# A change to a kernel

A Trainium2 kernel in raw Bass. Each change is traced through the code before it is run; then its result is given, and at the end why.

## The kernel

This version passes the check below.

~~~python
from contextlib import ExitStack
import concourse.bass as bass
from concourse import mybir
def conditional_residual_mlps(
    nc: bass.Bass,
    x: bass.AP,
    language: bass.AP,
    kind: bass.AP,
    W1: bass.AP,
    b1: bass.AP,
    W2: bass.AP,
    b2: bass.AP,
    gamma: bass.AP,
    beta: bass.AP,
    expert_wi: bass.AP,
    expert_wo: bass.AP,
    share_wi: bass.AP,
    share_wo: bass.AP,
    gate_vecs: bass.AP,
    gate_w1: bass.AP,
    gate_w2: bass.AP,
    out: bass.AP,
):
    f32 = mybir.dt.float32
    f32r = mybir.dt.float32r
    i32 = mybir.dt.int32
    ALU = mybir.AluOpType
    ACT = mybir.ActivationFunctionType
    AX = mybir.AxisListType
    B, S, D = x.shape
    L, _, A = W1.shape
    E, _, F = expert_wi.shape
    SH = share_wi.shape[0]
    T = gate_vecs.shape[0]
    G = SH + 1
    P = 128
    HB = P // A
    NH = B // HB
    HT = HB * S
    FC = F // P
    M = SH + E
    EPS = 1e-5
    assert S == P and D == P and HT == 512 and E == T + 1 and NH == 2 and FC == 4
    ALL, PARTS = None, (0, 1)
    EXTRA, BASE, PR = 2, B, B // 2
    SLOTS = EXTRA + BASE
    RUNS = ([("shared", 0, m, ALL) for m in range(SH)]
            + [("extra", x) for x in range(EXTRA)] + [("base", k) for k in range(BASE)]
            + [("shared", 1, m, part) for part in PARTS for m in range(SH)])
    SETS, RING = SH + SLOTS, M - SH
    UNITS = [(r, c) for r in range(len(RUNS)) for c in range(FC)]
    FIRST_SLOT, END_SLOT = SH, SH + SLOTS
    LAST = len(RUNS) - 1
    GATE_RUN = LAST - SH
    WARM, WARM_A = 8, 2
    NBUF = 3
    AHEAD = NBUF - 1
    PAIR = 2
    PAIRS = B // PAIR
    GATES = [END_SLOT * FC + 5, (GATE_RUN + 1) * FC + 1]
    BY_POOL = (0, 1)
    LAST_BY_ACT = (HB, HB + 1)
    MIXTURE_AT = [[(4 + i, i % G, b) for b in (2, 3) for i in range(G * (b - 2), G * (b - 1))],
                  [(4, 0, HB), (5, 0, HB + 1), (6, 1, HB), (7, 1, HB + 1), (9, 2, HB), (10, 2, HB + 1)]]
    HIGH_AT = {3: [(2, 0)], 4: [(2, 1)], 7: [(3, 0)], 8: [(3, 1)], 9: [(4, 0)], 10: [(4, 1)], 11: [(5, 0)], 12: [(5, 1)]}
    for w in range(SH + 3, SETS):
        HIGH_AT.update({(w - 3) * FC + 1: [(w, 0)], (w - 3) * FC + 3: [(w, 1)]})
    RESULTS = {16: 1, 18: 0}
    ctx = ExitStack()
    with ctx:
        def sb(name, shape, dt=f32):
            return ctx.enter_context(nc.sbuf_tensor(name, shape, dt))
        def sem(name):
            return ctx.enter_context(nc.semaphore(name))
        x_in = sb("x_in", [P, B, D])
        lang_p = sb("lang_p", [P, B], i32)
        kind_p = sb("kind_p", [P, B], i32)
        W1s = sb("W1s", [P, B, A])
        W2s = sb("W2s", [P, NH, D])
        b1_l = sb("b1_l", [L, HB, A])
        par_l = sb("par_l", [L, 3, D])
        gv = sb("gv", [P, T, E])
        gw1 = sb("gw1", [P, G, D])
        gw2 = sb("gw2", [P, G])
        w_raw = sb("w_raw", [P, 2, M, F])
        ident = sb("ident", [P, P])
        ones = sb("ones", [P, P])
        lang_no = sb("lang_no", [L, 1])
        one = sb("one", [1, 2])
        lang_f = sb("lang_f", [L, B])
        onehot = sb("onehot", [L, B])
        cols_c = sb("cols_c", [P, 3, B])
        warm = sb("warm", [P, HT], mybir.dt.bfloat16)
        xT = sb("xT", [P, B * S])
        hbd = sb("hbd", [P, NH, HT])
        xT_beta = sb("xT_beta", [P, B * S])
        z = sb("z", [P, B, D])
        stats = sb("stats", [P, B, 6])
        mv = sb("mv", [P, B, 2])
        minus_half = sb("minus_half", [P, PAIR])
        ve = sb("ve", [P, B])
        rstd = sb("rstd", [P, B])
        x1T = sb("x1T", [P, B * S])
        x1hl = sb("x1hl", [P, B, 2, S], f32r)
        xs = sb("xs", [P, B, 2, S], f32r)
        xe = sb("xe", [P, EXTRA, 2, S], f32r)
        wh = sb("wh", [P, 2, M, F], f32r)
        wl = sb("wl", [P, 2, M, F], f32r)
        hh = sb("hh", [P, NBUF, HT], f32r)
        hl = sb("hl", [P, NBUF, HT], f32r)
        mix = sb("mix", [P, G, B * S])
        gq = sb("gq", [P, T, E])
        gm = sb("gm", [P, T])
        gs = sb("gs", [P, T])
        kind_f = sb("kind_f", [P, B])
        seq_no = sb("seq_no", [P, B])
        key = sb("key", [P, B])
        sq = sb("sq", [P, B, B])
        sq2 = sb("sq2", [P, B, B])
        rank = sb("rank", [P, B])
        ts = sb("ts", [P, PR, 2])
        pd = sb("pd", [P, PR])
        tri = sb("tri", [P, PR, PR])
        before = sb("before", [P, PR])
        xr = sb("xr", [P, EXTRA, PR])
        xm = sb("xm", [P, EXTRA, PR])
        xu = sb("xu", [P, EXTRA, PR])
        xw = sb("xw", [P, EXTRA, PR])
        N_TAB = 2 * B + 2 * EXTRA
        tab = sb("tab", [P, N_TAB])
        tab_i = sb("tab_i", [P, N_TAB], i32)
        code = sb("code", [P, 2 * B + EXTRA * PR])
        picked = sb("picked", [P, 2 * T, 2 * B + EXTRA * PR])
        wslot = sb("wslot", [P, 2 * B + EXTRA * PR])
        es = sb("es", [P, B, S])
        ex = sb("ex", [P, EXTRA, S])
        gprod = sb("gprod", [P, NH, HB, G])
        gmax = sb("gmax", [P, NH, HB])
        ge = sb("ge", [P, NH, HB, G])
        gsum = sb("gsum", [P, NH, HB])
        grec = sb("grec", [P, NH, HB])
        g = sb("g", [P, NH, HB, G])
        prod = sb("prod", [P, G, S])
        prod2 = sb("prod2", [P, G // 2, S])
        prod1 = sb("prod1", [P, PAIR, S])
        comb = sb("comb", [P, B, S])
        last = sb("last", [P, HB, S])
        o_sb = sb("o_sb", [P, B, D])
        bank = [ctx.enter_context(nc.psum_tensor(f"bank{n}", [P, 512], f32)) for n in range(8)]
        h_ps = bank[0:NBUF]
        b1_ps = bank[1]
        cols_ps = bank[0]
        acc = bank[3:5]
        xt_ps = [bank[5], bank[3]]
        w1_ps = bank[6]
        y_ps = [bank[7], bank[5]]
        zt_ps = [bank[1:3], [bank[6], bank[5]]]
        gh_ps = bank[6]
        gl_ps = gh_ps[:, P:]
        last_acc = bank[7]
        t_ps = [bank[5], bank[5], bank[0], bank[1]]
        s_lang, s_kind, s_b1in, s_par, s_gv, s_gate = (
            sem(n) for n in ("s_lang", "s_kind", "s_b1in", "s_par", "s_gv", "s_gate"))
        s_x = [sem(f"s_x_half{h}") for h in range(NH)]
        s_w1 = [sem(f"s_w1_half{h}") for h in range(NH)]
        s_w2 = [sem(f"s_w2_half{h}") for h in range(NH)]
        s_wi = [sem(f"s_wi{w}") for w in range(SETS)]
        s_wo = [sem(f"s_wo{w}") for w in range(SETS)]
        s_ident = sem("s_ident")
        s_gb = sem("s_gb")
        s_ones = sem("s_ones")
        s_langno = sem("s_langno")
        s_zero = sem("s_zero")
        s_onehot = sem("s_onehot")
        s_warm = sem("s_warm")
        s_one = sem("s_one")
        s_cols = sem("s_cols")
        s_colsc = sem("s_colsc")
        s_xt = sem("s_xt")
        s_xtc = sem("s_xtc")
        s_h0 = sem("s_h0")
        s_h0a = [sem(f"s_h0a{h}") for h in range(NH)]
        s_y = sem("s_y")
        s_xb = sem("s_xb")
        s_stat = sem("s_stat")
        s_mv = sem("s_mv")
        s_rstd = sem("s_rstd")
        s_z = sem("s_z")
        s_zt = sem("s_zt")
        s_x1 = sem("s_x1")
        s_x1h = sem("s_x1h")
        s_x1l = sem("s_x1l")
        s_wh = [sem(f"s_wh{w}") for w in range(SETS)]
        s_wl = [sem(f"s_wl{w}") for w in range(SETS)]
        s_mm1 = sem("s_mm1")
        s_hh = sem("s_hh")
        s_hl = sem("s_hl")
        s_mm2 = sem("s_mm2")
        s_out = sem("s_out")
        s_gvq = sem("s_gvq")
        s_gve = sem("s_gve")
        s_gvp = sem("s_gvp")
        s_seqno = sem("s_seqno")
        s_tab = sem("s_tab")
        s_wslot = sem("s_wslot")
        s_xs = [sem(f"s_xs_pair{p}") for p in range(PR)]
        s_xe = sem("s_xe")
        s_es_base = sem("s_es_base")
        s_es = sem("s_es")
        s_ret = sem("s_ret")
        s_ga = sem("s_ga")
        s_gp = sem("s_gp")
        s_gl = sem("s_gl")
        s_gd = sem("s_gd")
        s_ge = sem("s_ge")
        s_g = sem("s_g")
        s_comb = sem("s_comb")
        s_ot = sem("s_ot")
        s_o = sem("s_o")
        s_store = sem("s_store")
        s_last = sem("s_last")
        s_part = sem("s_part")
        s_dve = sem("s_dve")
        s_pool = sem("s_pool")
        def half(h):
            return slice(h * HB, (h + 1) * HB)
        def cols(h):
            return slice(h * HT, (h + 1) * HT)
        def seq(b):
            return slice(b * S, (b + 1) * S)
        def pair(n):
            return slice(n * PAIR * S, (n + 1) * PAIR * S)
        def on_all(row):
            return row.rearrange("(a b) -> a b", a=1).to_broadcast([P, B])
        READS = [2 if run[0] == "base" else 1 for run in RUNS]
        def reads_until(r):
            return sum(READS[:r + 1])
        def set_of(r):
            return RUNS[r][2] if RUNS[r][0] == "shared" else r - FIRST_SLOT + SH
        def buf(w):
            return w if w < SH else SH + (w - SH) % RING
        def freed(w):
            return (FIRST_SLOT + w - SH - RING + 1) * FC
        def tokens(row, part):
            if part is ALL:
                return row
            n = S // len(PARTS)
            return row.rearrange("p (s t) -> p s t", t=S)[:, :, part * n:(part + 1) * n]
        def packed(row, r):
            run = RUNS[r]
            if run[0] == "shared":
                return row if run[3] is ALL else row[:, 0:HT // len(PARTS)].rearrange("p (s t) -> p s t", s=HB)
            return row[:, 0:S] if run[0] == "extra" else row[:, 0:2 * S].rearrange("p (s t) -> p s t", s=2)
        def x_of(r, lo):
            run = RUNS[r]
            if run[0] == "extra":
                return xe[:, run[1], lo, :]
            if run[0] == "base":
                return xs[:, run[1] // 2 * 2:run[1] // 2 * 2 + 2, lo, :]
            _, h, m, part = run
            n = S // len(PARTS)
            return x1hl[:, half(h), lo, slice(0, S) if part is ALL else slice(part * n, (part + 1) * n)]
        def acc_of(r):
            if RUNS[r][0] != "shared":
                return packed(acc[r % 2][:, :], r)
            _, h, m, part = RUNS[r]
            return tokens((last_acc if part is not ALL and m == SH - 1 else acc[r % 2])[:, :], part)
        results = list(RESULTS.values()) + list(range(len(RESULTS), PAIRS))
        block = ctx.enter_context(nc.Block())
        def load_adapters(engine, h, js):
            langs = []
            for j in js:
                lang = engine.value_load(lang_p[0:1, h * HB + j:h * HB + j + 1], min_val=0, max_val=L - 1)
                engine.dma_start(W1s[:, h * HB + j, :],
                                 W1[bass.ds(lang, 1), :, :].rearrange("l d a -> (l d) a")).then_inc(s_w1[h], 16)
                langs.append(lang)
            for j, lang in zip(js, langs):
                engine.dma_start(W2s[A * j:A * j + A, h, :],
                                 W2[bass.ds(lang, 1), :, :].rearrange("l a d -> (l a) d")).then_inc(s_w2[h], 16)
        @block.sync
        def _(sp):
            sp.dma_start(lang_p[:, :], on_all(language)).then_inc(s_lang, 16)
            sp.dma_start(x_in[:, half(0), :], x[half(0), :, :].rearrange("b s d -> s b d")).then_inc(s_x[0], 16)
            sp.dma_start(kind_p[:, :], on_all(kind)).then_inc(s_kind, 16)
            def load_wi(w, src):
                if w >= SH + RING:
                    sp.wait_ge(s_wl[w - RING], 2)
                sp.dma_start(w_raw[:, 0, buf(w), :], src).then_inc(s_wi[w], 16)
            def load_wo(w, src):
                sp.dma_start(w_raw[:, 1, buf(w), :].rearrange("p (c d) -> p c d", d=D),
                             src.rearrange("(c p) d -> p c d", p=P)).then_inc(s_wo[w], 16)
            def table(n, top):
                return sp.value_load(tab_i[0:1, n:n + 1], min_val=0, max_val=top)
            def load_slot(k):
                e = table(2 * B + k if k < EXTRA else B + k - EXTRA, E - 1)
                load_wi(SH + k, expert_wi[bass.ds(e, 1), :, :].rearrange("e d f -> (e d) f"))
                load_wo(SH + k, expert_wo[bass.ds(e, 1), :, :].rearrange("e f d -> (e f) d"))
            def put_back(p, order):
                sp.wait_ge(s_es, p + 1)
                for i in range(2):
                    sp.dma_start(mix[:, 0, :].rearrange("p (b s) -> p b s", s=S)[:, bass.ds(order[2 * p + i], 1), :],
                                 es[:, 2 * p + i:2 * p + i + 1, :]).then_inc(s_ret, 16)
            load_wi(0, share_wi[0, :, :])
            sp.wait_ge(s_lang, 16)
            load_adapters(sp, 0, (0, 1))
            load_adapters(sp, 1, range(HB))
            load_wo(0, share_wo[0, :, :])
            for m in range(1, SH):
                load_wi(m, share_wi[m, :, :])
                load_wo(m, share_wo[m, :, :])
            sp.wait_ge(s_tab, 1)
            order = [table(n, B - 1) for n in range(B)]
            sp.wait_ge(s_tab, 2)
            extras = [table(2 * B + EXTRA + k, B - 1) for k in range(EXTRA)]
            for k in range(RING):
                load_slot(k)
            sp.dma_start(gw1[:, :, :], gate_w1.rearrange("(i p) d -> p i d", p=P)).then_inc(s_gate, 16)
            sp.dma_start(gw2[:, :], gate_w2).then_inc(s_gate, 16)
            sp.wait_ge(s_x1h, PAIRS)
            sp.wait_ge(s_x1l, PAIRS)
            for k, b in enumerate(extras):
                sp.dma_start(xe[:, k:k + 1, :, :].bitcast(f32), x1hl[:, :, :, :].bitcast(f32)[:, bass.ds(b, 1), :, :]).then_inc(s_xe, 16)
            for n, b in enumerate(order):
                sp.dma_start(xs[:, n:n + 1, :, :].bitcast(f32), x1hl[:, :, :, :].bitcast(f32)[:, bass.ds(b, 1), :, :]).then_inc(s_xs[n // 2], 16)
            for k in range(RING, SLOTS):
                load_slot(k)
            for p in range(PR):
                put_back(p, order)
            for i, n in enumerate(list(RESULTS.values()) + list(range(len(RESULTS), PAIRS))):
                b = slice(n * PAIR, (n + 1) * PAIR)
                sp.wait_ge(s_o, i + 1)
                sp.dma_start(out[b, :, :].rearrange("b s d -> s b d"), o_sb[:, b, :]).then_inc(s_store, 16)
            sp.wait_ge(s_store, 16 * PAIRS)
        @block.gpsimd
        def _(pool):
            chain = [0]
            def link(ins):
                chain[0] += 1
                ins.then_inc(s_pool, 1)
                pool.wait_ge(s_pool, chain[0])
            nc.gpsimd.iota(lang_no[:, :], pattern=[[0, 1]], base=0, channel_multiplier=1,
                           allow_small_or_imprecise_dtypes=True).then_inc(s_langno, 1)
            nc.gpsimd.iota(seq_no[:, :], pattern=[[1, B]], base=0, channel_multiplier=0,
                           allow_small_or_imprecise_dtypes=True).then_inc(s_seqno, 1)
            link(nc.gpsimd.memset(ident[:, :], 0.0))
            nc.gpsimd.affine_select(out=ident[:, :], in_=ident[:, :], compare_op=ALU.not_equal, fill=1.0,
                                    base=0, pattern=[[-1, P]], channel_multiplier=1).then_inc(s_ident, 1)
            pool.dma_start(par_l[:, 1, :], gamma).then_inc(s_gb, 16)
            pool.dma_start(par_l[:, 2, :], beta).then_inc(s_gb, 16)
            pool.dma_start(gv[:, :, :].rearrange("p t e -> p (t e)"),
                           gate_vecs.rearrange("(o t) e -> o (t e)", o=1).to_broadcast([P, T * E])).then_inc(s_gv, 16)
            link(nc.gpsimd.memset(minus_half[:, :], -0.5))
            def inverse_deviation(n):
                pool.wait_ge(s_mv, PAIR * (n + 1))
                b = slice(n * PAIR, (n + 1) * PAIR)
                link(nc.gpsimd.tensor_scalar(ve[:, b], mv[:, b, 1], EPS, None, ALU.add))
                nc.gpsimd.tensor_tensor(rstd[:, b], ve[:, b], minus_half[:, :], ALU.pow).then_inc(s_rstd, 1)
            def weights_low(w, ks=(0, 1)):
                for k in ks:
                    pool.wait_ge(s_wh[w], k + 1)
                    nc.gpsimd.tensor_tensor(wl[:, k, buf(w), :], w_raw[:, k, buf(w), :],
                                            wh[:, k, buf(w), :].bitcast(f32), ALU.subtract).then_inc(s_wl[w], 1)
            inverse_deviation(0)
            inverse_deviation(1)
            inverse_deviation(2)
            inverse_deviation(3)
            weights_low(1, (1,))
            weights_low(2)
            for w in range(SH, SETS):
                weights_low(w)
            pool.wait_ge(s_g, 1)
            for b in BY_POOL:
                link(nc.gpsimd.tensor_tensor(prod[:, :, :], mix[:, :, seq(b)],
                                             g[:, 0, b, :].unsqueeze(2).to_broadcast([P, G, S]), ALU.mult))
                link(nc.gpsimd.tensor_tensor(prod2[:, :, :], prod[:, 0:2, :], prod[:, 2:4, :], ALU.add))
                link(nc.gpsimd.tensor_tensor(prod1[:, 0, :], prod2[:, 0, :], prod2[:, 1, :], ALU.add))
                nc.gpsimd.tensor_tensor(comb[:, b, :], prod1[:, 0, :], x1T[:, seq(b)], ALU.add).then_inc(s_part, 1)
            pool.wait_ge(s_g, 2)
            n, b, j = PAIRS - 1, slice(B - PAIR, B), slice(HB - PAIR, HB)
            pool.wait_ge(s_out, reads_until(LAST - 2))
            link(nc.gpsimd.tensor_tensor(prod[:, :, :].rearrange("p (i b) s -> p i b s", i=2),
                                         mix[:, 0:2, pair(n)].rearrange("p i (b s) -> p i b s", s=S),
                                         g[:, 1, j, 0:2].rearrange("p b i -> p i b").unsqueeze(3)
                                         .to_broadcast([P, 2, PAIR, S]), ALU.mult))
            link(nc.gpsimd.tensor_tensor(prod2[:, :, :], prod[:, 0:2, :], prod[:, 2:4, :], ALU.add))
            link(nc.gpsimd.tensor_tensor(prod1[:, :, :], prod2[:, :, :],
                                         x1T[:, pair(n)].rearrange("p (b s) -> p b s", s=S), ALU.add))
            pool.wait_ge(s_out, reads_until(LAST - 1))
            link(nc.gpsimd.tensor_tensor(prod[:, 0:2, :], mix[:, 2, pair(n)].rearrange("p (b s) -> p b s", s=S),
                                         g[:, 1, j, 2:3].to_broadcast([P, PAIR, S]), ALU.mult))
            nc.gpsimd.tensor_tensor(comb[:, b, :], prod1[:, :, :], prod[:, 0:2, :], ALU.add).then_inc(s_part, 1)
        @block.scalar
        def _(act):
            act.wait_ge(s_one, 1)
            nc.scalar.activation(one[:, 1:2], one[:, 0:1], ACT.Exp)
            act.dma_start(b1_l[:, :, :], b1.rearrange("l (r a) -> l r a", r=1).to_broadcast([L, HB, A])).then_inc(s_b1in, 16)
            act.dma_start(par_l[:, 0, :], b2).then_inc(s_par, 16)
            act.wait_ge(s_lang, 16)
            load_adapters(act, 0, (2, 3))
            act.dma_start(x_in[:, half(1), :], x[half(1), :, :].rearrange("b s d -> s b d")).then_inc(s_x[1], 16)
            def add_beta(h, js=range(HB)):
                act.wait_ge(s_colsc, 2)
                act.wait_ge(s_xtc, h + 1)
                for b in (h * HB + j for j in js):
                    nc.scalar.activation(xT_beta[:, seq(b)], xT[:, seq(b)], ACT.Identity,
                                         bias=cols_c[:, 2, b:b + 1]).then_inc(s_xb, 1)
            def adapter_relu(h, js):
                act.wait_ge(s_h0, h + 1)
                act.wait_ge(s_colsc, 1)
                act.wait_ge(s_zero, 1)
                for j in js:
                    rows = slice(A * j, A * j + A)
                    nc.scalar.activation(hbd[rows, h, seq(j)], w1_ps[rows, seq(j)], ACT.Relu,
                                         bias=cols_c[rows, 0, h * HB + j:h * HB + j + 1]).then_inc(s_h0a[h], 1)
            def x1_high(n):
                act.wait_ge(s_x1, n + 1)
                nc.scalar.activation(x1hl[:, n * PAIR:(n + 1) * PAIR, 0, :],
                                     x1T[:, pair(n)].rearrange("p (b s) -> p b s", s=S), ACT.Copy).then_inc(s_x1h, 1)
            def weights_high(w, k):
                act.wait_ge((s_wi, s_wo)[k][w], 16)
                if w >= SH + RING:
                    act.wait_ge(s_mm2, freed(w))
                nc.scalar.activation(wh[:, k, buf(w), :], w_raw[:, k, buf(w), :], ACT.Copy).then_inc(s_wh[w], 1)
            def hidden_high(u):
                act.wait_ge(s_mm1, u + 1)
                if u >= NBUF:
                    act.wait_ge(s_mm2, u - NBUF + 1)
                r = UNITS[u][0]
                nc.scalar.activation(packed(hh[:, u % NBUF, :], r), packed(h_ps[u % NBUF][:, :], r),
                                     ACT.Relu).then_inc(s_hh, 1)
            def shared_output(r):
                _, h, m, part = RUNS[r]
                act.wait_ge(s_mm2, (r + 1) * FC)
                act.wait_ge(s_out, reads_until(r - 1)) if r else None
                dst, src = tokens(mix[:, 1 + m, cols(h)], part), acc_of(r)
                if r == GATE_RUN:
                    dst, src = dst[:, :, 0], src[:, :, 0]
                nc.scalar.activation(dst, src, ACT.Copy).then_inc(s_out, 1)
            def gate_exp(h):
                act.wait_ge(s_gd, h + 1)
                nc.scalar.activation(ge[:, h, :, :], ge[:, h, :, :], ACT.Exp).then_inc(s_ge, 1)
            def last_term(b):
                nc.scalar.activation(last[:, b - HB, :], last_acc[:, seq(b - HB)], ACT.Copy,
                                     scale=g[:, 1, b - HB, G - 1:G]).then_inc(s_last, 1)
            def result(n):
                act.wait_ge(s_ot, results.index(n) + 1)
                nc.scalar.activation(o_sb[:, n * PAIR:(n + 1) * PAIR, :].rearrange("p b d -> p (b d)"),
                                     t_ps[n][:, 0:PAIR * S], ACT.Copy).then_inc(s_o, 1)
            weights_high(0, 0)
            adapter_relu(0, (0, 1))
            add_beta(0)
            act.wait_ge(s_gvq, 1)
            nc.scalar.activation(gq[:, :, :], gq[:, :, :], ACT.Exp).then_inc(s_gve, 1)
            act.wait_ge(s_xt, 2)
            nc.scalar.activation(xT[:, cols(1)], xt_ps[1][:, :], ACT.Copy).then_inc(s_xtc, 1)
            adapter_relu(1, range(HB))
            x1_high(0)
            x1_high(1)
            weights_high(0, 1)
            weights_high(1, 0)
            for u, (r, c) in enumerate(UNITS):
                hidden_high(u)
                if u == 0:
                    weights_high(1, 1)
                if u in (2, 3):
                    add_beta(1, (2 * u - 4, 2 * u - 3))
                if u in (5, 6):
                    x1_high(u - 3)
                for w, k in HIGH_AT.get(u, ()):
                    weights_high(w, k)
                if r and RUNS[r - 1][0] == "shared" and c == (2 if r <= FIRST_SLOT else 1):
                    shared_output(r - 1)
                for h in range(NH):
                    if u == GATES[h] + 3:
                        gate_exp(h)
                if u - GATES[0] in RESULTS:
                    result(RESULTS[u - GATES[0]])
            act.wait_ge(s_g, 2)
            act.wait_ge(s_mm2, len(UNITS))
            for b in LAST_BY_ACT:
                last_term(b)
            result(2)
        @block.vector
        def _(dve):
            chain = [0]
            def link(ins):
                chain[0] += 1
                ins.then_inc(s_dve, 1)
                dve.wait_ge(s_dve, chain[0])
            nc.vector.memset(warm[:, :], 0.0).then_inc(s_warm, 1)
            nc.vector.memset(one[:, 0:1], 1.0).then_inc(s_one, 1)
            nc.vector.memset(hbd[:, :, :], 0.0).then_inc(s_zero, 1)
            nc.vector.memset(ones[:, :], 1.0).then_inc(s_ones, 1)
            dve.wait_ge(s_lang, 16)
            link(nc.vector.tensor_copy(lang_f[:, :], lang_p[0:L, :]))
            dve.wait_ge(s_langno, 1)
            nc.vector.tensor_scalar(onehot[:, :], lang_f[:, :], lang_no[:, :], None, ALU.is_equal).then_inc(s_onehot, 1)
            def tt(dst, a, b, op):
                link(nc.vector.tensor_tensor(dst, a, b, op))
            def stt(dst, a, scalar, b, op0, op1):
                link(nc.vector.scalar_tensor_tensor(out=dst, in0=a, scalar=scalar, in1=b, op0=op0, op1=op1))
            def total(dst, src):
                link(nc.vector.tensor_reduce(dst, src, AX.X, ALU.add))
            def across(v, n):
                return v.unsqueeze(1).to_broadcast([P, n, v.shape[1]])
            def down(v, n):
                return v.unsqueeze(2).to_broadcast([P, v.shape[1], n])
            no_p, no_x = seq_no[:, 0:PR], seq_no[:, 0:EXTRA]
            lower, upper = ts[:, :, 0], ts[:, :, 1]
            t_order, t_base = tab[:, 0:B], tab[:, B:2 * B]
            t_extra, t_extra_seq = tab[:, 2 * B:2 * B + EXTRA], tab[:, 2 * B + EXTRA:]
            def sort_by_type():
                dve.wait_ge(s_kind, 16)
                dve.wait_ge(s_seqno, 1)
                link(nc.vector.tensor_copy(kind_f[:, :], kind_p[:, :]))
                stt(key[:, :], kind_f[:, :], float(B), seq_no[:, :], ALU.mult, ALU.add)
                tt(sq[:, :, :], across(key[:, :], B), down(key[:, :], B), ALU.is_lt)
                total(rank[:, :], sq[:, :, :])
                tt(sq[:, :, :], across(rank[:, :], B), down(seq_no[:, :], B), ALU.is_equal)
                tt(sq2[:, :, :], sq[:, :, :], across(seq_no[:, :], B), ALU.mult)
                total(t_order, sq2[:, :, :])
                tt(sq[:, :, :], sq[:, :, :], across(kind_f[:, :], B), ALU.mult)
                total(ts[:, :, :].rearrange("p n i -> p (n i)"), sq[:, :, :])
                nc.vector.tensor_copy(tab_i[:, 0:B], t_order).then_inc(s_tab, 1)
            def slot_tables():
                tt(t_base.rearrange("p (n i) -> p n i", i=2), down(lower, 2), across(seq_no[:, 0:2], PR), ALU.add)
                tt(pd[:, :], upper, lower, ALU.subtract)
                tt(tri[:, :, :], across(no_p, PR), down(no_p, PR), ALU.is_lt)
                tt(tri[:, :, :], tri[:, :, :], across(pd[:, :], PR), ALU.mult)
                total(before[:, :], tri[:, :, :])
                tt(xr[:, :, :], down(no_x, PR), across(before[:, :], EXTRA), ALU.subtract)
            def extra_tables():
                tt(xm[:, :, :], xr[:, :, :], across(pd[:, :], EXTRA), ALU.is_lt)
                stt(xm[:, :, :], xr[:, :, :], 0.0, xm[:, :, :], ALU.is_ge, ALU.mult)
                stt(xu[:, :, :], xr[:, :, :], 2.0, across(lower, EXTRA), ALU.add, ALU.add)
                tt(xw[:, :, :], xu[:, :, :], xm[:, :, :], ALU.mult)
                total(t_extra, xw[:, :, :])
            def extra_tables_2():
                tt(xw[:, :, :], xm[:, :, :], across(t_order.rearrange("p (n i) -> p n i", i=2)[:, :, 1], EXTRA), ALU.mult)
                total(t_extra_seq, xw[:, :, :])
                nc.vector.tensor_copy(tab_i[:, B:], tab[:, B:]).then_inc(s_tab, 1)
            def slot_weights():
                base, extra = code[:, 0:2 * B], code[:, 2 * B:]
                for e in range(2):
                    stt(base.rearrange("p (n e j) -> p n e j", e=2, j=2)[:, :, e, :], ts[:, :, :], float(E),
                        down(t_base.rearrange("p (n e) -> p n e", e=2)[:, :, e], 2), ALU.mult, ALU.add)
                stt(extra.rearrange("p (x n) -> p x n", n=PR), across(upper, EXTRA), float(E), xu[:, :, :],
                    ALU.mult, ALU.add)
            def slot_weights_2():
                dve.wait_ge(s_gvp, 1)
                for t in range(T):
                    for k in range(2):
                        ins = nc.vector.tensor_scalar(picked[:, 2 * t + k, :], code[:, :], float(t * E + t + k),
                                                      gq[:, t, t + k:t + k + 1], ALU.is_equal, ALU.mult)
                link(ins)
                total(wslot[:, :], picked[:, :, :].rearrange("p n c -> p c n"))
                nc.vector.tensor_tensor(wslot[:, 2 * B:], wslot[:, 2 * B:], xm[:, :, :].rearrange("p x n -> p (x n)"),
                                        ALU.mult).then_inc(s_wslot, 1)
            def adapter_relu(h, js):
                dve.wait_ge(s_h0, h + 1)
                dve.wait_ge(s_zero, 1)
                for j in js:
                    rows = slice(A * j, A * j + A)
                    nc.vector.tensor_scalar(hbd[rows, h, seq(j)], w1_ps[rows, seq(j)],
                                            cols_c[rows, 0, h * HB + j:h * HB + j + 1], 0.0, ALU.add,
                                            ALU.max).then_inc(s_h0a[h], 1)
            def norm_stats(n):
                h = n // 2
                dve.wait_ge(s_y, h + 1)
                for b in range(n * PAIR, (n + 1) * PAIR):
                    nc.vector.bn_stats(stats[:, b, :], y_ps[h][:, seq(b - h * HB)]).then_inc(s_stat, 1)
                for b in range(n * PAIR, (n + 1) * PAIR):
                    dve.wait_ge(s_stat, b + 1)
                    nc.vector.bn_aggr(mv[:, b, :], stats[:, b, :]).then_inc(s_mv, 1)
            def norm_apply(n):
                h = n // 2
                dve.wait_ge(s_rstd, n + 1)
                for b in range(n * PAIR, (n + 1) * PAIR):
                    dve.wait_ge(s_mv, b + 1)
                    nc.vector.tensor_scalar(z[:, b, :], y_ps[h][:, seq(b - h * HB)], mv[:, b, 0:1], rstd[:, b:b + 1],
                                            ALU.subtract, ALU.mult).then_inc(s_z, 1)
            def x1_transposed(n):
                h, k = divmod(n, 2)
                dve.wait_ge(s_zt, n + 1)
                dve.wait_ge(s_xb, PAIR * (n + 1))
                for i in range(PAIR):
                    b = n * PAIR + i
                    ins = nc.vector.scalar_tensor_tensor(out=x1T[:, seq(b)], in0=zt_ps[h][k][:, seq(i)],
                                                         scalar=cols_c[:, 1, b:b + 1], in1=xT_beta[:, seq(b)],
                                                         op0=ALU.mult, op1=ALU.add)
                ins.then_inc(s_x1, 1)
            def x1_low(n):
                dve.wait_ge(s_x1h, n + 1)
                b = slice(n * PAIR, (n + 1) * PAIR)
                nc.vector.tensor_tensor(x1hl[:, b, 1, :], x1T[:, pair(n)].rearrange("p (b s) -> p b s", s=S),
                                        x1hl[:, b, 0, :].bitcast(f32), ALU.subtract).then_inc(s_x1l, 1)
            def weights_low(m, k):
                dve.wait_ge(s_wh[m], k + 1)
                nc.vector.tensor_tensor(wl[:, k, m, :], w_raw[:, k, m, :], wh[:, k, m, :].bitcast(f32),
                                        ALU.subtract).then_inc(s_wl[m], 1)
            def hidden_low(u):
                dve.wait_ge(s_hh, u + 1)
                r = UNITS[u][0]
                nc.vector.scalar_tensor_tensor(out=packed(hl[:, u % NBUF, :], r),
                                               in0=packed(h_ps[u % NBUF][:, :], r), scalar=0.0,
                                               in1=packed(hh[:, u % NBUF, :].bitcast(f32), r), op0=ALU.max,
                                               op1=ALU.subtract).then_inc(s_hl, 1)
            def slot_output(r):
                dve.wait_ge(s_mm2, (r + 1) * FC)
                dve.wait_ge(s_out, reads_until(r - 1))
                kind_of, k = RUNS[r]
                if kind_of == "extra":
                    nc.vector.tensor_copy(ex[:, k, :], acc_of(r)).then_inc(s_out, 1)
                    return
                dve.wait_ge(s_wslot, 1)
                p, i = divmod(k, 2)
                for j in range(2):
                    w, src, dst = wslot[:, 4 * p + 2 * i + j:4 * p + 2 * i + j + 1], acc_of(r)[:, j, :], es[:, 2 * p + j, :]
                    if i == 0:
                        ins = nc.vector.tensor_scalar(dst, src, w, None, ALU.mult)
                    else:
                        ins = nc.vector.scalar_tensor_tensor(out=dst, in0=src, scalar=w, in1=dst, op0=ALU.mult,
                                                             op1=ALU.add)
                    ins.then_inc(s_out, 1)
            def extra_output(p, x):
                if x == 0:
                    dve.wait_ge(s_out, reads_until(FIRST_SLOT + EXTRA + 2 * p + 1))
                else:
                    dve.wait_ge(s_es_base, p + 1)
                n, dst = 2 * B + x * PR + p, es[:, 2 * p + 1, :]
                ins = nc.vector.scalar_tensor_tensor(out=dst, in0=ex[:, x, :], scalar=wslot[:, n:n + 1],
                                                     in1=dst, op0=ALU.mult, op1=ALU.add)
                ins.then_inc(s_es_base if x < EXTRA - 1 else s_es, 1)
            def gate_products(h):
                dve.wait_ge(s_ga, h + 1)
                nc.vector.scalar_tensor_tensor(out=gprod[:, h, :, :],
                                               in0=gh_ps[:, 0:HB].unsqueeze(2).to_broadcast([P, HB, G]), scalar=0.0,
                                               in1=gw2[:, :].unsqueeze(1).to_broadcast([P, HB, G]), op0=ALU.max,
                                               op1=ALU.mult).then_inc(s_gp, 1)
            def gate_shift(h):
                dve.wait_ge(s_gl, h + 1)
                logits = gl_ps[:, 0:HB * G].rearrange("p (b g) -> p b g", g=G)
                link(nc.vector.tensor_reduce(gmax[:, h, :], logits, AX.X, ALU.max))
                nc.vector.tensor_tensor(ge[:, h, :, :], logits, gmax[:, h, :].unsqueeze(2).to_broadcast([P, HB, G]),
                                        ALU.subtract).then_inc(s_gd, 1)
            def gate_weights(h):
                dve.wait_ge(s_ge, h + 1)
                link(nc.vector.tensor_reduce(gsum[:, h, :], ge[:, h, :, :], AX.X, ALU.add))
                link(nc.vector.reciprocal(grec[:, h, :], gsum[:, h, :]))
                nc.vector.tensor_tensor(g[:, h, :, :], ge[:, h, :, :], grec[:, h, :].unsqueeze(2).to_broadcast([P, HB, G]),
                                        ALU.mult).then_inc(s_g, 1)
                dve.wait_ge(s_g, h + 1)
            done = {}
            def mixture_term(i, b):
                if b in done:
                    dve.wait_ge(s_dve, done[b])
                h, j = divmod(b, HB)
                ins = nc.vector.scalar_tensor_tensor(
                    out=comb[:, b, :], in0=mix[:, i, seq(b)] if h == 0 or i < G - 1 else last_acc[:, seq(j)],
                    scalar=g[:, h, j, i:i + 1], in1=comb[:, b, :] if i else x1T[:, seq(b)],
                    op0=ALU.mult, op1=ALU.add)
                if i == G - 1 or (i == G - 2 and b in LAST_BY_ACT):
                    ins.then_inc(s_comb, 1)
                else:
                    chain[0] += 1
                    ins.then_inc(s_dve, 1)
                    done[b] = chain[0]
            dve.wait_ge(s_cols, 1)
            nc.vector.tensor_copy(cols_c[:, 0, :], b1_ps[:, 0:B]).then_inc(s_colsc, 1)
            dve.wait_ge(s_xt, 1)
            nc.vector.tensor_copy(xT[:, cols(0)], xt_ps[0][:, :]).then_inc(s_xtc, 1)
            sort_by_type()
            dve.wait_ge(s_colsc, 1)
            adapter_relu(0, (2, 3))
            weights_low(0, 0)
            slot_tables()
            dve.wait_ge(s_cols, 2)
            nc.vector.tensor_copy(cols_c[:, 1:3, :].rearrange("p n b -> p (n b)"),
                                  cols_ps[:, 0:2 * B]).then_inc(s_colsc, 1)
            dve.wait_ge(s_gv, 16)
            link(nc.vector.tensor_scalar(gv[:, :, :], gv[:, :, :], 10.0, None, ALU.mult))
            link(nc.vector.tensor_reduce(gm[:, :], gv[:, :, :], AX.X, ALU.max))
            nc.vector.tensor_tensor(gq[:, :, :], gv[:, :, :], gm[:, :].unsqueeze(2).to_broadcast([P, T, E]),
                                    ALU.subtract).then_inc(s_gvq, 1)
            norm_stats(0)
            norm_stats(1)
            extra_tables()
            dve.wait_ge(s_colsc, 2)
            norm_apply(0)
            norm_apply(1)
            x1_transposed(0)
            x1_transposed(1)
            x1_low(0)
            x1_low(1)
            norm_stats(2)
            weights_low(0, 1)
            weights_low(1, 0)
            for u, (r, c) in enumerate(UNITS):
                hidden_low(u)
                if u == 0:
                    norm_stats(3)
                    extra_tables_2()
                if u in (1, 2):
                    norm_apply(u + 1)
                if u in (4, 5):
                    x1_transposed(u - 2)
                if u in (6, 7):
                    x1_low(u - 4)
                if u == 9:
                    dve.wait_ge(s_gve, 1)
                    link(nc.vector.tensor_reduce(gs[:, :], gq[:, :, :], AX.X, ALU.add))
                    link(nc.vector.reciprocal(gm[:, :], gs[:, :]))
                    nc.vector.tensor_tensor(gq[:, :, :], gq[:, :, :], gm[:, :].unsqueeze(2).to_broadcast([P, T, E]),
                                            ALU.mult).then_inc(s_gvp, 1)
                if u == 11:
                    slot_weights()
                if u == 13:
                    slot_weights_2()
                if r and RUNS[r - 1][0] != "shared" and c == 1:
                    slot_output(r - 1)
                if r and RUNS[r - 1][0] == "base" and RUNS[r - 1][1] % 2 and c > 1:
                    extra_output(RUNS[r - 1][1] // 2, c - 2)
                for h in range(NH):
                    if u == GATES[h] + 2:
                        gate_products(h)
                        gate_shift(h)
                    if u == GATES[h] + 3:
                        gate_weights(h)
                    for at, i, b in MIXTURE_AT[h]:
                        if u == GATES[h] + at:
                            if h and i and b == HB:
                                dve.wait_ge(s_out, reads_until(LAST - 3 + i))
                            mixture_term(i, b)
            dve.wait_ge(s_mm2, len(UNITS))
            dve.wait_ge(s_last, len(LAST_BY_ACT))
            dve.wait_ge(s_part, len(BY_POOL) + 1)
            for b in range(B - PAIR, B):
                mixture_term(G - 1, b)
            dve.wait_ge(s_ot, PAIRS)
            dve.wait_ge(s_o, PAIRS - 1)
            nc.vector.tensor_copy(o_sb[:, B - PAIR:B, :].rearrange("p b d -> p (b d)"),
                                  t_ps[PAIRS - 1][:, 0:PAIR * S]).then_inc(s_o, 1)
        @block.tensor
        def _(pe):
            def transpose_x(h):
                pe.wait_ge(s_x[h], 16)
                for j in range(HB):
                    mm = nc.tensor.transpose(xt_ps[h][:, seq(j)], x_in[:, h * HB + j, :], ident[:, :])
                mm.then_inc(s_xt, 1)
            def adapter_in(h):
                pe.wait_ge(s_xtc, h + 1)
                pe.wait_ge(s_w1[h], 16 * HB)
                if h:
                    pe.wait_ge(s_h0a[h - 1], HB)
                nc.tensor.matmul(w1_ps[:, :], W1s[:, half(h), :], xT[:, cols(h)],
                                 start=True, stop=True).then_inc(s_h0, 1)
            def residual(h):
                if h:
                    pe.wait_ge(s_xtc, 1)
                nc.tensor.matmul(y_ps[h][:, :], ident[:, :], x_in[:, half(h), :], start=True, stop=False,
                                 skip_group_check=True)
            def residual_bias(h):
                for j in range(HB):
                    nc.tensor.matmul(y_ps[h][:, seq(j)], onehot[:, h * HB + j:h * HB + j + 1].to_broadcast([L, P]),
                                     par_l[:, 0, :], start=False, stop=False, skip_group_check=True)
            def adapter_out(h):
                pe.wait_ge(s_w2[h], 16 * HB)
                pe.wait_ge(s_h0a[h], HB)
                for j in range(HB):
                    mm = nc.tensor.matmul(y_ps[h][:, seq(j)], hbd[:, h, seq(j)], W2s[:, h, :],
                                          start=False, stop=(j == HB - 1), skip_group_check=True)
                mm.then_inc(s_y, 1)
            def transpose_z(n):
                h, k = divmod(n, 2)
                pe.wait_ge(s_z, PAIR * (n + 1))
                if n == 2:
                    pe.wait_ge(s_h0a[1], HB)
                for i in range(PAIR):
                    mm = nc.tensor.transpose(zt_ps[h][k][:, seq(i)], z[:, n * PAIR + i, :], ident[:, :])
                mm.then_inc(s_zt, 1)
            def first_product(u):
                r, c = UNITS[u]
                run, w = RUNS[r], set_of(r)
                if c == 0 and r < END_SLOT:
                    pe.wait_ge(s_wh[w], 1)
                    pe.wait_ge(s_wl[w], 1)
                reads = c == 0 and {("shared", 0, 0, ALL): (s_x1h, PAIRS // 2), ("extra", 0): (s_xe, 16 * EXTRA),
                                    }.get(run)
                if reads:
                    pe.wait_ge(*reads)
                if c == 0 and run[0] == "base" and run[1] % 2 == 0:
                    pe.wait_ge(s_xs[run[1] // 2], 32)
                if u >= NBUF:
                    pe.wait_ge(s_hl, u - NBUF + 1)
                dst, chunk = packed(h_ps[u % NBUF][:, :], r), slice(c * P, (c + 1) * P)
                nc.tensor.matmul(dst, wh[:, 0, buf(w), chunk], x_of(r, 0), start=True, stop=False)
                nc.tensor.matmul(dst, wl[:, 0, buf(w), chunk], x_of(r, 0), start=False, stop=False)
                if u == 0:
                    pe.wait_ge(s_x1l, PAIRS // 2)
                nc.tensor.matmul(dst, wh[:, 0, buf(w), chunk], x_of(r, 1), start=False, stop=True).then_inc(s_mm1, 1)
            def second_product(u):
                r, c = UNITS[u]
                w, dst, chunk = set_of(r), acc_of(r), slice(c * P, (c + 1) * P)
                hi, lo = (packed(v[:, u % NBUF, :], r) for v in (hh, hl))
                if c == 0 and r < END_SLOT:
                    pe.wait_ge(s_wh[w], 2)
                    pe.wait_ge(s_wl[w], 2)
                pe.wait_ge(s_hh, u + 1)
                if c == 0 and r >= 2:
                    pe.wait_ge(s_out, reads_until(r - 2))
                nc.tensor.matmul(dst, wh[:, 1, buf(w), chunk], hi, start=(c == 0), stop=False)
                nc.tensor.matmul(dst, wl[:, 1, buf(w), chunk], hi, start=False, stop=False)
                pe.wait_ge(s_hl, u + 1)
                nc.tensor.matmul(dst, wh[:, 1, buf(w), chunk], lo, start=False, stop=(c == FC - 1)).then_inc(s_mm2, 1)
            def gate_hidden(h):
                for i in range(G):
                    mm = nc.tensor.matmul(gh_ps[:, 0:HB], gw1[:, i, :], mix[:, i, cols(h)][:, 0:HT:S],
                                          start=(i == 0), stop=(i == G - 1))
                mm.then_inc(s_ga, 1)
            def gate_logits(h):
                pe.wait_ge(s_gp, h + 1)
                nc.tensor.matmul(gl_ps[:, 0:HB * G], ones[:, :], gprod[:, h, :, :].rearrange("p b g -> p (b g)"),
                                 start=True, stop=True).then_inc(s_gl, 1)
            def transpose_result(n):
                if n < PAIRS // 2 and results.index(n):
                    pe.wait_ge(s_o, results.index(n))
                for i in range(PAIR):
                    b, dst = n * PAIR + i, t_ps[n][:, seq(i)]
                    if b in BY_POOL:
                        pe.wait_ge(s_part, BY_POOL.index(b) + 1)
                    else:
                        pe.wait_ge(s_comb, b + 1 - len(BY_POOL))
                    if b in LAST_BY_ACT:
                        nc.tensor.matmul(dst, comb[:, b, :], ident[:, :], start=True, stop=False)
                        pe.wait_ge(s_last, b - HB + 1)
                        mm = nc.tensor.matmul(dst, last[:, b - HB, :], ident[:, :], start=False, stop=True)
                    else:
                        mm = nc.tensor.transpose(dst, comb[:, b, :], ident[:, :])
                mm.then_inc(s_ot, 1)
            def keep_warm(n):
                for _ in range(n):
                    nc.tensor.matmul(acc[1][:, :], warm[:, 0:P], warm[:, :], start=True, stop=True)
            pe.wait_ge(s_warm, 1)
            keep_warm(WARM)
            pe.wait_ge(s_ident, 1)
            pe.wait_ge(s_onehot, 1)
            pe.wait_ge(s_b1in, 16)
            nc.tensor.matmul(b1_ps[:, 0:B], b1_l[:, :, :].rearrange("l r a -> l (r a)"), onehot[:, :],
                             start=True, stop=True).then_inc(s_cols, 1)
            transpose_x(0)
            residual(0)
            adapter_in(0)
            pe.wait_ge(s_par, 16)
            residual_bias(0)
            pe.wait_ge(s_gb, 32)
            for n in (1, 2):
                mm = nc.tensor.matmul(cols_ps[:, (n - 1) * B:n * B], par_l[:, n, :], onehot[:, :],
                                      start=True, stop=True)
            mm.then_inc(s_cols, 1)
            keep_warm(WARM_A)
            adapter_out(0)
            transpose_x(1)
            residual(1)
            residual_bias(1)
            adapter_in(1)
            transpose_z(0)
            transpose_z(1)
            adapter_out(1)
            for u in range(AHEAD):
                first_product(u)
            for u, (r, c) in enumerate(UNITS):
                if u + AHEAD < len(UNITS):
                    first_product(u + AHEAD)
                for h in range(NH):
                    if u == GATES[h] + 1:
                        gate_logits(h)
                second_product(u)
                if u == 2:
                    transpose_z(2)
                    transpose_z(3)
                for h in range(NH):
                    if u == GATES[h]:
                        pe.wait_ge(s_out, reads_until((END_SLOT - 1, GATE_RUN)[h]))
                        if h == 0:
                            pe.wait_ge(s_gate, 32)
                            pe.wait_ge(s_ones, 1)
                            pe.wait_ge(s_ret, 16 * B)
                        gate_hidden(h)
                if u - GATES[0] in RESULTS:
                    transpose_result(RESULTS[u - GATES[0]])
            for n in range(PAIRS // 2, PAIRS):
                transpose_result(n)
_INS = ['x', 'itok_B_0_8', 'itok_B_0_2', 'L0_cond_W1', 'L0_cond_b1', 'L0_cond_W2', 'L0_cond_b2', 'L0_cond_gamma',
        'L0_cond_beta', 'L1_cond_expert_wi', 'L1_cond_expert_wo', 'L1_cond_share_wi', 'L1_cond_share_wo',
        'L1_cond_gate_vecs', 'L1_cond_gate_w1', 'L1_cond_gate_w2']
def kernel(**inputs):
    import numpy as _np
    import concourse.bacc as _bacc
    from concourse import mybir as _mybir
    from concourse.bass_utils import run_bass_kernel_spmd as _run
    nc = _bacc.Bacc("TRN2", target_bir_lowering=False, num_devices=1)
    arrays, args = {}, []
    for name in _INS:
        a = _np.ascontiguousarray(inputs[name])
        arrays[f"in_{name}_dram"] = a
        args.append(nc.dram_tensor(f"in_{name}_dram", a.shape, _mybir.dt.from_np(a.dtype), kind="ExternalInput").ap())
    shape = inputs['x'].shape
    args.append(nc.dram_tensor("out_0_dram", shape, _mybir.dt.from_np(_np.dtype('float32')),
                               kind="ExternalOutput").ap())
    conditional_residual_mlps(nc, *args)
    r = _run(nc, [arrays], core_ids=[0])
    return r.results[0]["out_0_dram"]
~~~

## The check

Each version is built for the chip and then run in the instruction-level simulator with its race detector on. The run must end, and the outputs must be finite and agree with the reference within bounds. A version can fail by a data race, a semaphore race, a deadlock, NaN or inf, wrong values, a read of memory that it has not written, or a refusal by the build. The simulator fills memory that was never written with NaN and refuses most reads of bytes that still belong to an earlier tile.

## Change 1, to the kernel above

~~~diff
--- before.py
+++ after.py
@@ -57,7 +57,7 @@
     AHEAD = NBUF - 1
     PAIR = 2
     PAIRS = B // PAIR
-    GATES = [END_SLOT * FC + 5, (GATE_RUN + 1) * FC + 1]
+    GATES = [END_SLOT * FC + 8, (GATE_RUN + 1) * FC + 1]
     BY_POOL = (0, 1)
     LAST_BY_ACT = (HB, HB + 1)
     MIXTURE_AT = [[(4 + i, i % G, b) for b in (2, 3) for i in range(G * (b - 2), G * (b - 1))],
@@ -320,9 +320,13 @@
             sp.wait_ge(s_x1l, PAIRS)
             for k, b in enumerate(extras):
                 sp.dma_start(xe[:, k:k + 1, :, :].bitcast(f32), x1hl[:, :, :, :].bitcast(f32)[:, bass.ds(b, 1), :, :]).then_inc(s_xe, 16)
-            for n, b in enumerate(order):
-                sp.dma_start(xs[:, n:n + 1, :, :].bitcast(f32), x1hl[:, :, :, :].bitcast(f32)[:, bass.ds(b, 1), :, :]).then_inc(s_xs[n // 2], 16)
-            for k in range(RING, SLOTS):
+            for p in range(PR):
+                for n in (2 * p, 2 * p + 1):
+                    sp.dma_start(xs[:, n:n + 1, :, :].bitcast(f32),
+                                 x1hl[:, :, :, :].bitcast(f32)[:, bass.ds(order[n], 1), :, :]).then_inc(s_xs[p], 16)
+                if p:
+                    load_slot(RING + p - 1)
+            for k in range(RING + PR - 1, SLOTS):
                 load_slot(k)
             for p in range(PR):
                 put_back(p, order)
~~~

### Trace

1. The diff, in order.
 - Hunk 1: `GATES[0]` goes from `END_SLOT * FC + 5` to `+ 8`. It is a unit index used on ACT, DVE and PE; it places gate 0, `MIXTURE_AT[0]` and, through `u - GATES[0] in RESULTS`, the early results. Touched: bank 6 (`gh_ps`), bank 5 (`t_ps[0]`, `t_ps[1]`), `s_ga`, `s_gp`, `s_gl`, `s_gd`, `s_ge`, `s_g`, `s_comb`, `s_ot`, `s_o`.
 - Hunk 2: SP interleaves the `xs` copies (now by pair, `s_xs[p]`) with `load_slot(RING + p - 1)` for p = 1..3; the rest start at `RING + PR - 1`. Touched: `xs`, `w_raw`, `s_wi`, `s_wo`, waits on `s_wl`.

2. Constants. `prod[:, 2:4, :]` added into `prod2` of size G//2 gives G = 4, SH = 3. `HT == 512` with S = 128 gives HB = 4, B = 8, PAIRS = 4, PR = 4. SLOTS = 10. RUNS holds 3 + 2 + 8 + 6 = 19 entries, so UNITS has 76, u = 0..75. END_SLOT = 13, LAST = 18, GATE_RUN = 15. GATES was [57, 65] and is [60, 65].

3. Hunk 2, coverage. Are all slots loaded once? p = 1, 2, 3 load RING, RING+1, RING+2; the tail starts at RING+3 and runs to 9. Each slot is loaded once. Copies: n = 0..7 with `s_xs[p]` receiving 2 × 16 = 32, matching `pe.wait_ge(s_xs[run[1] // 2], 32)`. Closed.

4. Hunk 2, waiting. `load_wi` has `sp.wait_ge(s_wl[w - RING], 2)`, now ahead of `xs` pairs 2 and 3. Can SP block a copy that its own wait needs? RING = E is not printed as a number; EXTRA = 2 extras for T types suggests E = 4, and the waited sets are w - RING = 3, 4, 5 whatever RING is. ACT casts those at u = 7 to 12 by `HIGH_AT`, and Pool follows with `weights_low`. Their sources are slots 0..2, issued in the earlier `for k in range(RING)`. PE units up to 14 need only `s_xe`, issued before the loop. The first unit needing pair 2 is run 9, u = 36. No cycle. The `w_raw` rewrite is covered by both `s_wl` counts, and Pool's subtract itself waits on ACT's `s_wh`. Closed.

5. Hunk 1, gate 0 itself. PE at u = 60 waits `s_out` for run 12 and `s_ret` 128, then issues `gate_hidden(0)`. At u = 61 `gate_logits(0)` waits `s_gp`, which DVE gives at its u = 62 after `hidden_low(62)`; that needs `first_product(62)`, issued in PE's iteration 60. No cycle. ACT exponentiates at u = 63, DVE's `gate_weights(0)` follows at 63. Gate 1 rewrites bank 6 at PE u = 65, after `second_product(65)` waited `s_hl` 66, which DVE gives after its reads of bank 6 at u = 62. Ordered.

6. `MIXTURE_AT[0]` runs at 60 + 4 .. 60 + 11 = 64..71, inside 75. Sequences 2 and 3 are finished.

7. `RESULTS = {16: 1, 18: 0}`. Do the early results still fire? Before: 57 + 16 = 73 and 57 + 18 = 75, the last unit. Now: 60 + 16 = 76 and 60 + 18 = 78. The loop `for u, (r, c) in enumerate(UNITS)` ends at 75. On PE neither `transpose_result(1)` nor `transpose_result(0)` is issued, and on ACT neither `result(1)` nor `result(0)`.

8. Is there a fallback? PE ends with `for n in range(PAIRS // 2, PAIRS): transpose_result(n)`, only n = 2, 3. Each does one `mm.then_inc(s_ot, 1)`, so `s_ot` ends at 2. `results` is [1, 0, 2, 3]. ACT's closing `result(2)` waits `s_ot` for `results.index(2) + 1` = 3, which never comes. DVE waits `dve.wait_ge(s_ot, PAIRS)`, 4, never met. SP waits `sp.wait_ge(s_o, i + 1)` with i = 0; the only remaining `s_o` increments lie behind ACT's and DVE's stuck waits. Three engines stand still for ever.

9. Could something fail sooner? Steps 3 to 6 leave the earlier flow ordered, and the omitted instructions take writes and reads of bank 5 away without adding any. Nothing wrong reaches `out`, since no store is issued. The hang follows from counts alone, on every schedule; the Trainium skill's page on debugging hangs names an unsatisfiable set of semaphore waits as a usual kernel-level cause.

10. Forecast: the SP interleave is sound, but moving `GATES[0]` by 3 pushes both early results past unit 75, `s_ot` stops at 2 where 3 and 4 are awaited, and the run should deadlock.

Verdict before the run: it deadlocks (chance of passing: 2 in 100).

### Result

The version deadlocked.

~~~text
DeadlockException: Deadlock detected!
simulate(): machine quiescent with 6 timeline(s) still parked — deadlock:
  Core 0: ACT is stuck at I-1043 (Activation, kernel.py:451): s_ot (Sem215) is 2 and must be >= 3. Everything found on this core that adds to it has run; PE I-2355 (Matmult, kernel.py:842) is the last in program order.
  Core 0: DVE is stuck at I-1494 (EventSemaphore, just before kernel.py:745): s_ot (Sem215) is 2 and must be >= 4. Everything found on this core that adds to it has run; PE I-2355 (Matmult, kernel.py:842) is the last in program order.
  Core 0: PL is stuck at I-2370 (EventSemaphore, just after kernel.py:395): barrier_Pool_Activation_PE_DVE_SP_gather (Sem96) is 1 and must be >= 4. ACT I-2361 (Drain, just after kernel.py:451) would add 1, but comes 2 instructions after I-1043, where ACT is stuck; 2 more instructions would add to it.
  Core 0: SP is stuck at I-535 (DMACopy, kernel.py:336): s_o (Sem216) is 0 and must be >= 1. ACT I-1043 (Activation, kernel.py:451) would add 1, but ACT is stuck at it; 1 more instruction would add to it.
  Core 0: PE is stuck at I-2364 (EventSemaphore, just after kernel.py:842): barrier_Pool_Activation_PE_DVE_SP_release (Sem97) is 0 and must be >= 1. PL I-2371 (EventSemaphore) would add 4, but comes 1 instruction after I-2370, where PL is stuck.
~~~

## Trying a fix

Steps 7 and 8 found this: `s_ot` is 2 where ACT's `result(2)` needs 3 and DVE needs 4, and SP's `s_o` stays 0. The offsets in `RESULTS` must keep units 73 and 75, so 16 and 18 become 13 and 15 beside the later gate.

~~~diff
--- before.py
+++ after.py
@@ -66,5 +66,5 @@
     for w in range(SH + 3, SETS):
         HIGH_AT.update({(w - 3) * FC + 1: [(w, 0)], (w - 3) * FC + 3: [(w, 1)]})
-    RESULTS = {16: 1, 18: 0}
+    RESULTS = {13: 1, 15: 0}
     ctx = ExitStack()
     with ctx:
~~~

With `GATES[0]` at 60, the early results fire at units 73 and 75 on PE and ACT again, so `s_ot` reaches 4 and `s_o` follows. Sequences 2 and 3 finish on DVE at units 67 and 71, before result 1; their `s_comb` counts still precede those of units 74 and 75. The remaining risk is a race in the terms of both halves, now interleaved at units 69 to 71, which DVE's queue order should cover. Chance of passing: 92 in 100.

The patched version passed the check.

The pass confirms that the patch cures the fault: both early pairs run again, `GATES[0]` stays at 60 and the copy interleave stays, in a version not run on a chip. "must keep units 73 and 75" is too strong: units up to 75 whose waits resolve would do. Given up is slack: DVE ends sequence 3 at 71, not 68, before pair 1's transpose at 73. The try names DVE's queue order as the cover for the interleaved terms, but queue order alone does not make an earlier write of `comb` visible to a later read: within a sequence the terms are ordered by `dve.wait_ge(s_dve, done[b])` in `mixture_term`, and different sequences write different slices of `comb`. Neither hunk was tested alone.

## Why change 1 failed

The rule comes from the code: an increment that a later wait counts needs a loop index that occurs. Before the change, base 57 kept both offsets inside `UNITS`, with the second exactly on its last unit, so any later base without smaller offsets loses a pair. A chip would hang too (not run), because the missing increments are absent from the program.

The trace in hindsight. Step 7 decided it, and step 8 carried it to the counts that the message reports.

Step 4 is false where it says "PE units up to 14 need only `s_xe`": unit 12 also waits `s_wh[3]` and `s_wl[3]`, and other units wait `s_hl`. Its conclusion holds, since the loads of sets 3 to 5 are issued before the new waits and pair 2 is first needed at unit 36. Its E = 4 is a guess that decides nothing.

Step 8's three engines are those at the kernel's own waits; the message adds Pool and PE at the barrier. SP reaching its `s_o` wait settles that the interleaved loads did not block it, and the patched version passed with them in place.

To carry over. When a base index is moved, add it to every offset keyed on it and compare the sum with the loop's last index, on the engine that increments and the engine that waits. An offset past the end silently drops increments that later waits still count.
